# Prologue of the AdaLN + bit-linear FFN kernel: summing the ternary w2 on the TensorEngine, and rescheduling the first up, down and relu steps

A Trainium2 kernel in raw Bass, reviewed for correctness before it was run.

## The reference

~~~python
import numpy as np
import jax
import jax.numpy as jnp
def _softmax(x, axis=-1):
    return jax.nn.softmax(x, axis=axis)
def _gelu(x):
    return jax.nn.gelu(x, approximate=True)
def _silu(x):
    return jax.nn.silu(x)
def _sigmoid(x):
    return jax.nn.sigmoid(x)
def _layernorm(x, axis=-1, eps=1e-05):
    m = jnp.mean(x, axis=axis, keepdims=True)
    v = jnp.var(x, axis=axis, keepdims=True)
    return (x - m) / jnp.sqrt(v + eps)
def _scatter_add(tgt, idx, src, axis=0):
    return tgt.at[idx].add(src)
def _segment_sum(src, seg, n):
    return jax.ops.segment_sum(src, seg, n)
kernel_name = 'mk_adaln_ffn_d1_seqx_r4_2a9412'
def setup_inputs(seed: int=0):
    np.random.seed(seed)
    _w = jnp.asarray
    def _rec_inputs():
        import jax
        import jax.numpy as jnp
        _rk = jax.random.key(seed)
        x = -0.000125 + 0.9999 * jax.random.normal(jax.random.fold_in(_rk, 1), (2, 1024, 256), jnp.float32)
        _lenS = 1024 - jax.random.randint(jax.random.fold_in(_rk, 7), (2,), 0, max(1, 1024 // 4) + 1, jnp.int32)
        _lenS2 = 1024 - jax.random.randint(jax.random.fold_in(_rk, 8), (2,), 0, max(1, 1024 // 4) + 1, jnp.int32)
        cond_512 = 0.0061147 + 1.02565 * jax.random.normal(jax.random.fold_in(_rk, 11), (2, 128), jnp.float32)
        return (x, cond_512)
    x, cond_512 = _rec_inputs()
    def _L0_cond_setup():
        import jax, jax.numpy as jnp
        import numpy as np
        B, S, D, H, C = (8, 1024, 256, 64, 128)
        INIT_RANGE = 0.01
        key = jax.random.key(seed)
        ks = jax.random.split(key, 6)
        return {'hidden_states': jax.random.normal(ks[0], (B, S, D), dtype=jnp.float32), 'conditions': jax.random.normal(ks[1], (B, C), dtype=jnp.float32), 'down_project': jax.random.normal(ks[2], (D, H), dtype=jnp.float32) * INIT_RANGE, 'down_gamma': jax.random.normal(ks[3], (C, H), dtype=jnp.float32), 'down_beta': jnp.zeros((C, H), dtype=jnp.float32), 'up_project': jax.random.normal(ks[4], (H, D), dtype=jnp.float32) * INIT_RANGE, 'up_gamma': jax.random.normal(ks[5], (C, D), dtype=jnp.float32), 'up_beta': jnp.zeros((C, D), dtype=jnp.float32)}
    _L0_cond_all = _L0_cond_setup()
    _L0_cond_in = {k: v for k, v in _L0_cond_all.items() if k in ('down_project', 'down_gamma', 'down_beta', 'up_project', 'up_gamma', 'up_beta')}
    del _L0_cond_all
    def _L0_ffn_setup():
        import jax, jax.numpy as jnp
        import numpy as np
        EPS = 1e-05
        def rmsnorm(x):
            return x * jax.lax.rsqrt(jnp.mean(x * x, axis=-1, keepdims=True) + EPS)
        def act_quant(x):
            scale = 127.0 / jnp.clip(jnp.max(jnp.abs(x), axis=-1, keepdims=True), 1e-05)
            q = jnp.clip(jnp.round(x * scale), -128.0, 127.0) / scale
            return x + jax.lax.stop_gradient(q - x)
        def weight_quant(w):
            scale = 1.0 / jnp.clip(jnp.mean(jnp.abs(w)), 1e-05)
            q = jnp.clip(jnp.round(w * scale), -1.0, 1.0) / scale
            return w + jax.lax.stop_gradient(q - w)
        def bitlinear(x, w, b):
            xq = act_quant(rmsnorm(x))
            wq = weight_quant(w)
            return jnp.einsum('bsd,fd->bsf', xq, wq) + b
        key = jax.random.key(seed)
        k0, k1, k2 = jax.random.split(key, 3)
        B, S, D, F = (2, 2048, 256, 1024)
        x = jax.random.normal(k0, (B, S, D), dtype=jnp.float32)
        w1 = jax.random.normal(k1, (F, D), dtype=jnp.float32) * (1.0 / np.sqrt(D))
        b1 = jnp.zeros((F,), dtype=jnp.float32)
        w2 = jax.random.normal(k2, (D, F), dtype=jnp.float32) * (1.0 / np.sqrt(F))
        b2 = jnp.zeros((D,), dtype=jnp.float32)
        return {'x': x, 'w1': w1, 'b1': b1, 'w2': w2, 'b2': b2}
    _L0_ffn_all = _L0_ffn_setup()
    _L0_ffn_in = {k: v for k, v in _L0_ffn_all.items() if k in ('w1', 'b1', 'w2', 'b2')}
    del _L0_ffn_all
    return {'x': x, 'cond_512': cond_512, 'L0_cond_down_project': _L0_cond_in['down_project'], 'L0_cond_down_gamma': _L0_cond_in['down_gamma'], 'L0_cond_down_beta': _L0_cond_in['down_beta'], 'L0_cond_up_project': _L0_cond_in['up_project'], 'L0_cond_up_gamma': _L0_cond_in['up_gamma'], 'L0_cond_up_beta': _L0_cond_in['up_beta'], 'L0_ffn_w1': _L0_ffn_in['w1'], 'L0_ffn_b1': _L0_ffn_in['b1'], 'L0_ffn_w2': _L0_ffn_in['w2'], 'L0_ffn_b2': _L0_ffn_in['b2']}
def reference(x, cond_512, L0_cond_down_project, L0_cond_down_gamma, L0_cond_down_beta, L0_cond_up_project, L0_cond_up_gamma, L0_cond_up_beta, L0_ffn_w1, L0_ffn_b1, L0_ffn_w2, L0_ffn_b2):
    import jax
    import jax.numpy as jnp
    def _L0_cond_ref(hidden_states, conditions, down_project, down_gamma, down_beta, up_project, up_gamma, up_beta):
        import jax, jax.numpy as jnp
        import numpy as np
        B, S, D, H, C = (8, 1024, 256, 64, 128)
        INIT_RANGE = 0.01
        dg = conditions @ down_gamma
        db = conditions @ down_beta
        ug = conditions @ up_gamma
        ub = conditions @ up_beta
        w_down = down_project[None, :, :] * dg[:, None, :] + db[:, None, :]
        down = jnp.einsum('bsd,bdh->bsh', hidden_states, w_down)
        act = jax.nn.relu(down)
        w_up = up_project[None, :, :] * ug[:, None, :] + ub[:, None, :]
        up = jnp.einsum('bsh,bhd->bsd', act, w_up)
        return up + hidden_states
    def _L0_ffn_ref(x, w1, b1, w2, b2):
        import jax, jax.numpy as jnp
        import numpy as np
        EPS = 1e-05
        def rmsnorm(x):
            return x * jax.lax.rsqrt(jnp.mean(x * x, axis=-1, keepdims=True) + EPS)
        def act_quant(x):
            scale = 127.0 / jnp.clip(jnp.max(jnp.abs(x), axis=-1, keepdims=True), 1e-05)
            q = jnp.clip(jnp.round(x * scale), -128.0, 127.0) / scale
            return x + jax.lax.stop_gradient(q - x)
        def weight_quant(w):
            scale = 1.0 / jnp.clip(jnp.mean(jnp.abs(w)), 1e-05)
            q = jnp.clip(jnp.round(w * scale), -1.0, 1.0) / scale
            return w + jax.lax.stop_gradient(q - w)
        def bitlinear(x, w, b):
            xq = act_quant(rmsnorm(x))
            wq = weight_quant(w)
            return jnp.einsum('bsd,fd->bsf', xq, wq) + b
        h = bitlinear(x, w1, b1)
        h = jax.nn.gelu(h, approximate=False)
        return bitlinear(h, w2, b2)
    x = x + _L0_ffn_ref(_L0_cond_ref(x, cond_512, L0_cond_down_project, L0_cond_down_gamma, L0_cond_down_beta, L0_cond_up_project, L0_cond_up_gamma, L0_cond_up_beta), L0_ffn_w1, L0_ffn_b1, L0_ffn_w2, L0_ffn_b2)
    return x
_drawn_inputs = setup_inputs
def setup_inputs(seed=0):
    import zlib
    import numpy as np
    out = dict(_drawn_inputs(seed))
    spreads = {'L0_cond_down_beta': (0.0, 0.349),
     'L0_cond_up_beta': (0.0, 0.1),
     'L0_ffn_b1': (0.0, 0.1),
     'L0_ffn_b2': (0.0, 0.1)}
    factors = {'L0_cond_down_project': 8.0,
     'L0_cond_down_gamma': 8.0,
     'L0_cond_up_project': 4.16,
     'L0_cond_up_gamma': 3.907}
    for name, (base, spread) in spreads.items():
        noise = np.random.default_rng([zlib.crc32(name.encode()), seed]).standard_normal(out[name].shape)
        drawn = base * np.exp(spread * noise) if base else spread * noise
        out[name] = jnp.asarray(drawn.astype(out[name].dtype))
    for name, factor in factors.items():
        out[name] = (out[name] * factor).astype(out[name].dtype)
    return out
~~~

## The kernel before

This version passed the check below.

~~~python
import concourse.bass as bass
from concourse import mybir
from contextlib import ExitStack
P = 128
SLOTS = 2
PAIRS = 8
D, H, F = 256, 64, 1024
DK, FK = D // P, F // P
HALF = 512
Q_MAX, EPS, TINY = 127.0, 1e-5, 1e-5
ROUND = 12582912.0
OFFSET = 1536.0
MAGIC = ROUND + 0x6600
FIRST_LOOPED, LAST_LOOPED = 1, PAIRS - 4
def adaln_ffn(nc, x_tok, x_dim, down_pack, up_pack, w1_t, w2_t, b1_rows, b2_rows, out):
    F32, F16, BF16 = mybir.dt.float32, mybir.dt.float16, mybir.dt.bfloat16
    ALU, ACT, AX = mybir.AluOpType, mybir.ActivationFunctionType, mybir.AxisListType
    with ExitStack() as ctx:
        def sb(name, shape, dt=F32):
            return ctx.enter_context(nc.sbuf_tensor(name, shape, dt))
        def pb(name, shape, dt=F32):
            return ctx.enter_context(nc.psum_tensor(name, shape, dt))
        def sem(name):
            return ctx.enter_context(nc.semaphore(name))
        x = sb("x", [P, PAIRS, SLOTS, D])
        xd = sb("xd", [P, PAIRS, DK, SLOTS, P])
        y = sb("y", [P, PAIRS, SLOTS, D])
        g = sb("g", [P, PAIRS, SLOTS, F])
        dpk = sb("dpk", [P, 2 + 2 * H + DK * H])
        upk = sb("upk", [P, 3 * D])
        cond = sb("cond", [P, SLOTS, P])
        wd = sb("wd", [P, SLOTS, DK, H])
        wu_gamma = sb("wu_gamma", [P, D])
        wu = sb("wu", [P, SLOTS, D])
        act = sb("act", [P, PAIRS, P])
        act_now = sb("act_now", [P, P])
        w1 = sb("w1", [P, DK, F])
        w2 = sb("w2", [P, FK, D])
        w1q = sb("w1q", [P, DK, F], F16)
        w2q = sb("w2q", [P, FK, D], F16)
        w2s = sb("w2s", [P, FK // 2, D], F16)
        b1f = sb("b1f", [P, F])
        b2 = sb("b2", [P, D])
        q1 = sb("q1", [P, SLOTS, D])
        q2 = sb("q2", [P, SLOTS, F])
        q1t = sb("q1t", [P, SLOTS, DK, P], F16)
        q2t = sb("q2t", [P, SLOTS, FK, P], F16)
        inv = sb("inv", [P, SLOTS, P], BF16)
        invt = sb("invt", [P, SLOTS, P], BF16)
        junk = sb("junk", [P, SLOTS, F], BF16)
        junk_y = sb("junk_y", [P, SLOTS, D], BF16)
        ident = sb("ident", [P, P], F16)
        identb = sb("identb", [P, P], BF16)
        ones = sb("ones", [P, P])
        round_col = sb("round_col", [P, 1])
        neg_offset = sb("neg_offset", [P, P], F16)
        NS = 2 * SLOTS
        neg_half = sb("neg_half", [P, NS])
        ms = sb("ms", [P, NS])
        mx = sb("mx", [P, NS])
        var = sb("var", [P, NS])
        rms = sb("rms", [P, NS])
        top = sb("top", [P, NS])
        step = sb("step", [P, NS])
        scale = sb("scale", [P, NS])
        m = sb("m", [P, NS])
        ws = sb("ws", [P, NS])
        iws = sb("iws", [P, NS])
        deq = sb("deq", [P, PAIRS + 2, NS])
        rest = sb("rest", [P, 3, SLOTS])
        asum = sb("asum", [P, 4])
        h0 = pb("h0", [P, F])
        h1 = pb("h1", [P, F])
        h_ps = [h0, h1]
        q2t_ps = pb("q2t_ps", [P, FK, P], F16)
        out_ps = pb("out_ps", [P, SLOTS, D])
        up_ps = pb("up_ps", [P, SLOTS, D])
        q1t_ps = pb("q1t_ps", [P, 2 * HALF], F16)
        q1t_view = q1t_ps[:, 0:SLOTS * DK * P].rearrange("p (s k t) -> p s k t", s=SLOTS, k=DK)
        invt_view = q1t_ps[:, HALF:HALF + SLOTS * P].bitcast(BF16).rearrange("p (s t) -> p s t", s=SLOTS)
        dcond_ps = h0[:, 0:SLOTS * 2 * H].rearrange("p (s a n) -> p s a n", s=SLOTS, a=2)
        ucond_ps = h1[:, 0:2 * D]
        wsum_ps = q1t_ps[:, 0:2].bitcast(F32)
        q2t_flat = q2t_ps[:, :, :].rearrange("p k t -> p (k t)").bitcast(F32)
        out_flat = out_ps[:, :, :].rearrange("p s n -> p (s n)")
        GROUPS = [(0, 1, h0[:, HALF:HALF + P]), (1, 1, q2t_flat[:, 0:P]), (2, 2, q2t_flat[:, 0:2 * P]),
                  (4, 4, out_flat[:, 0:4 * P])]
        dpk_in, upk_in, w1_in, w2_in = sem("dpk_in"), sem("upk_in"), sem("w1_in"), sem("w2_in")
        b1_zero, b1_in, b2_in = sem("b1_zero"), sem("b1_in"), sem("b2_in")
        x_in = [sem(f"x_in{i}") for i in range(len(GROUPS))]
        xd_in = [sem(f"xd_in{i}") for i in range(len(GROUPS))]
        pool_set, dve_set = sem("pool_set"), sem("dve_set")
        ident_set = sem("ident_set")
        cond_set, dcond_done, ucond_done = sem("cond_set"), sem("dcond_done"), sem("ucond_done")
        wd_scaled, wd_ready, wu_scaled, wu_ready = sem("wd_scaled"), sem("wd_ready"), sem("wu_scaled"), sem("wu_ready")
        down_done, act_ready = sem("down_done"), sem("act_ready")
        asum_act, asum_dve = sem("asum_act"), sem("asum_dve")
        wsum_done, ws_ready, iws_ready = sem("wsum_done"), sem("ws_ready"), sem("iws_ready")
        w_round_act = sem("w_round_act")
        w1_round, w1_low, w1_ready = sem("w1_round"), sem("w1_low"), sem("w1_ready")
        w2_round, w2_low, w2_ready = sem("w2_round"), sem("w2_low"), sem("w2_ready")
        w2s_step = sem("w2s_step")
        b1_rest, round_set = sem("b1_rest"), sem("round_set")
        act_copied, up_done, y_ready, xb_ready = sem("act_copied"), sem("up_done"), sem("y_ready"), sem("xb_ready")
        ysq_done, ymax_done = sem("ysq_done"), sem("ymax_done")
        gsq_done, gmax_done = sem("gsq_done"), sem("gmax_done")
        var_done, rms_done, top_done, step_done = sem("var_done"), sem("rms_done"), sem("top_done"), sem("step_done")
        deq_done, scale_done, m_ready = sem("deq_done"), sem("scale_done"), sem("m_ready")
        inv_done, inv_part = sem("inv_done"), sem("inv_part")
        inv_ready = sem("inv_ready")
        q1_ready, q1t_done = sem("q1_ready"), sem("q1t_done")
        q1t_ready, invt_ready = sem("q1t_ready"), sem("invt_ready")
        ffn1_done = [sem(f"ffn1_done{s}") for s in range(SLOTS)]
        gelu_done = [sem(f"gelu_done{s}") for s in range(SLOTS)]
        q2_ready = [sem(f"q2_ready{s}") for s in range(SLOTS)]
        q2t_done = [sem(f"q2t_done{s}") for s in range(SLOTS)]
        q2t_ready = [sem(f"q2t_ready{s}") for s in range(SLOTS)]
        ffn2_done = [sem(f"ffn2_done{s}") for s in range(SLOTS)]
        out_ready, stored = sem("out_ready"), sem("stored")
        passed = sem("passed")
        def exists(k):
            return not isinstance(k, int) or 0 <= k < PAIRS
        def wait(eng, semaphore, count):
            if not isinstance(count, int) or count > 0:
                eng.wait_ge(semaphore, count)
        def apart(eng):
            eng.sem_inc(passed, 1)
        def run(eng, step_of, before=lambda j: None):
            for j in range(-3, FIRST_LOOPED):
                before(j)
                step_of(j)
            before(FIRST_LOOPED)
            with eng.Fori(FIRST_LOOPED, LAST_LOOPED + 1) as j:
                step_of(j)
            for j in range(LAST_LOOPED + 1, PAIRS + 1):
                step_of(j)
        def low_half(words):
            return words.bitcast(F16).rearrange("p (n two) -> p n two", two=2)[:, :, 0]
        def upper_half(words):
            return words.bitcast(BF16).rearrange("p (n two) -> p n two", two=2)[:, :, 1]
        block = ctx.enter_context(nc.Block())
        @block.sync
        def _(sp):
            def load_group(n):
                at, count, _ = GROUPS[n]
                sp.dma_start(xd[:, at:at + count], x_dim[:, at:at + count]).then_inc(xd_in[n], 16)
                sp.dma_start(x[:, at:at + count], x_tok[:, at:at + count]).then_inc(x_in[n], 16)
            sp.dma_start(dpk[:], down_pack).then_inc(dpk_in, 16)
            sp.dma_start(upk[:], up_pack).then_inc(upk_in, 16)
            sp.wait_ge(b1_zero, 1)
            sp.dma_start(b1f[64:67, :], b1_rows).then_inc(b1_in, 16)
            load_group(0)
            sp.dma_start(w1[:], w1_t).then_inc(w1_in, 16)
            load_group(1)
            sp.dma_start(w2[:], w2_t).then_inc(w2_in, 16)
            load_group(2)
            sp.dma_start(b2[:], b2_rows).then_inc(b2_in, 16)
            load_group(3)
            def store(j):
                if exists(j - 1):
                    sp.wait_ge(out_ready, j)
                    sp.dma_start(out[:, j - 1], x[:, j - 1]).then_inc(stored, 16)
            run(sp, store)
            sp.wait_ge(stored, 16 * PAIRS)
        @block.tensor
        def _(pe):
            def conditioning():
                pe.wait_ge(cond_set, 1)
                for s in range(SLOTS):
                    mm = pe.matmul(dcond_ps[:, s].rearrange("p a n -> p (a n)"), cond[:, s, :], dpk[:, 2:2 + 2 * H],
                                   start=True, stop=True)
                mm.then_inc(dcond_done, 1)
                pe.wait_ge(upk_in, 16)
                for s in range(SLOTS):
                    mm = pe.matmul(ucond_ps[H * s:H * (s + 1), :], cond[:, s, 0:H], upk[:, 0:2 * D],
                                   start=True, stop=True)
                mm.then_inc(ucond_done, 1)
            def down(n):
                at, count, bank = GROUPS[n]
                pe.wait_ge(xd_in[n], 16)
                pe.wait_ge(wd_ready, 1)
                for k in range(DK):
                    for s in range(SLOTS):
                        mm = pe.matmul(bank[H * s:H * (s + 1), :], wd[:, s, k, :], xd[:, at:at + count, k, s, :],
                                       start=(k == 0), stop=(k == DK - 1))
                mm.then_inc(down_done, 1)
            def weight_sum(n):
                pe.wait_ge(asum_act, n + 1)
                pe.wait_ge(asum_dve, n + 1)
                for k in range(2):
                    mm = pe.matmul(wsum_ps, ones[:, :], asum[:, 2 * n + k:2 * n + k + 1], start=(k == 0), stop=(k == 1))
                mm.then_inc(wsum_done, 1)
            def up(k):
                wait(pe, act_copied, k + 1)
                wait(pe, y_ready, k)
                if isinstance(k, int) and k == 0:
                    pe.wait_ge(wu_ready, 1)
                pe.matmul(up_ps[:, :, :].rearrange("p s n -> p (s n)"), act_now[:, :],
                          wu[:, :, :].rearrange("p s n -> p (s n)"), start=True, stop=True).then_inc(up_done, 1)
            def transpose_q1(k):
                wait(pe, q1_ready, k + 1)
                wait(pe, inv_ready, k + 1)
                wait(pe, q1t_ready, k)
                wait(pe, invt_ready, k)
                for s in range(SLOTS):
                    for c in range(DK):
                        pe.transpose(q1t_view[:, s, c, :], low_half(q1[:, s, P * c:P * (c + 1)]), ident[:, :])
                for s in range(SLOTS):
                    mm = pe.transpose(invt_view[:, s, :], inv[:, s, :], identb[:, :])
                mm.then_inc(q1t_done, 1)
            def first_layer(j, s):
                wait(pe, q1t_ready, j + 1)
                wait(pe, invt_ready, j + 1)
                wait(pe, gelu_done[s], j)
                for c in range(DK):
                    if isinstance(j, int) and j == 0:
                        pe.wait_ge(w1_ready, c + 1)
                    for n in range(F // HALF):
                        cols = slice(HALF * n, HALF * (n + 1))
                        pe.matmul(h_ps[s][:, cols], q1t[:, s, c, :], w1q[:, c, cols], start=(c == 0), stop=False)
                if isinstance(j, int) and j == 0:
                    pe.wait_ge(b1_rest, 2)
                for n in range(F // HALF):
                    cols = slice(HALF * n, HALF * (n + 1))
                    mm = pe.matmul(h_ps[s][:, cols], invt[:, s, :], upper_half(b1f[:, cols]), start=False, stop=True)
                mm.then_inc(ffn1_done[s], 1)
            def transpose_q2(j, s):
                wait(pe, q2_ready[s], j + 1)
                wait(pe, q2t_ready[1 - s], j if s == 0 else j + 1)
                for c in range(FK):
                    mm = pe.transpose(q2t_ps[:, c, :], low_half(q2[:, s, P * c:P * (c + 1)]), ident[:, :])
                mm.then_inc(q2t_done[s], 1)
            def second_layer(j, s):
                wait(pe, q2t_ready[s], j + 1)
                wait(pe, out_ready, j)
                if isinstance(j, int) and j == 0 and s == 0:
                    pe.wait_ge(w2_ready, 2)
                    pe.wait_ge(w2s_step, 3)
                pe.matmul(out_ps[:, s, :], neg_offset[:, :], w2s[:, 0, :], start=True, stop=False)
                for c in range(FK):
                    mm = pe.matmul(out_ps[:, s, :], q2t[:, s, c, :], w2q[:, c, :], start=False, stop=(c == FK - 1))
                mm.then_inc(ffn2_done[s], 1)
            def before(j):
                if j == -3:
                    pe.wait_ge(dpk_in, 16)
                    conditioning()
                    down(0)
                if j == -2:
                    down(1)
                    weight_sum(0)
                if j == -1:
                    pe.wait_ge(ws_ready, 1)
                    pe.wait_ge(ident_set, 2)
                if j == 0:
                    down(2)
                    weight_sum(1)
                    up(2)
                    down(3)
                    pe.wait_ge(ws_ready, 2)
            def iteration(j):
                if exists(j + 1):
                    transpose_q1(j + 1)
                if exists(j - 1):
                    transpose_q2(j - 1, 0)
                if not isinstance(j, int) or j in (-3, 0) or (j > 0 and exists(j + 3)):
                    up(j + 3)
                if isinstance(j, int) and j == -1:
                    up(1)
                if exists(j + 1):
                    first_layer(j + 1, 0)
                if exists(j - 1):
                    transpose_q2(j - 1, 1)
                if exists(j + 1):
                    first_layer(j + 1, 1)
                if exists(j - 1):
                    second_layer(j - 1, 0)
                    second_layer(j - 1, 1)
            run(pe, iteration, before)
        @block.scalar
        def _(a):
            a.wait_ge(b1_zero, 1)
            for b in range(2):
                a.dma_start(b1f[32 * b:32 * b + 3, :], b1_rows).then_inc(b1_in, 16)
            a.preload_act_table(ACT.Gelu)
            def relu(n):
                at, count, bank = GROUPS[n]
                a.wait_ge(down_done, n + 1)
                if n == 0:
                    a.activation(act_now[:, :], bank, ACT.Relu).then_inc(act_copied, 1)
                else:
                    a.activation(act[:, at:at + count, :].rearrange("p i t -> p (i t)"), bank, ACT.Relu)\
                        .then_inc(act_ready, 1)
            def round_weights(n, raw, col):
                a.wait_ge(iws_ready, n + 1)
                a.activation(raw, raw, ACT.Identity, bias=round_col[:, 0:1], scale=iws[:, col:col + 1])\
                    .then_inc(w_round_act, 1)
            def gelu(j, s):
                wait(a, ffn1_done[s], j + 1)
                wait(a, deq_done, j + 1)
                apart(a)
                a.activation(g[:, j, s, :], h_ps[s][:, :], ACT.Gelu, scale=deq[:, j, SLOTS + s:SLOTS + s + 1])\
                    .then_inc(gelu_done[s], 1)
            def square_g(j, s):
                wait(a, gelu_done[s], j + 1)
                wait(a, var_done, j + 2)
                apart(a)
                a.activation(junk[:, s, :], g[:, j, s, :], ACT.Square, scale=F ** -0.5,
                             accum_out=ms[:, s:s + 1]).then_inc(gsq_done, 1)
            def square_y(k):
                wait(a, y_ready, k + 1)
                wait(a, var_done, k)
                apart(a)
                for s in range(SLOTS):
                    last = a.activation(junk_y[:, s, :], y[:, k, s, :], ACT.Square, scale=D ** -0.5,
                                        accum_out=ms[:, SLOTS + s:SLOTS + s + 1])
                last.then_inc(ysq_done, 1)
            def copy_q1t(k):
                wait(a, q1t_done, k + 1)
                wait(a, ffn1_done[1], k)
                a.activation(q1t[:, :, :, :].rearrange("p s k t -> p (s k t)"), q1t_ps[:, 0:SLOTS * DK * P],
                             ACT.Copy, bias=-OFFSET).then_inc(q1t_ready, 1)
                a.activation(invt[:, :, :], invt_view, ACT.Copy).then_inc(invt_ready, 1)
            def copy_q2t(j, s):
                wait(a, q2t_done[s], j + 1)
                wait(a, ffn2_done[s], j)
                a.activation(q2t[:, s].rearrange("p k t -> p (k t)").bitcast(F32), q2t_flat, ACT.Copy)\
                    .then_inc(q2t_ready[s], 1)
            def before(j):
                if j == -3:
                    relu(0)
                if j == -2:
                    a.wait_ge(w1_in, 16)
                    a.activation(junk[:, 0, :], w1[:, 0, :], ACT.Abs, accum_out=asum[:, 0:1]).then_inc(asum_act, 1)
                    square_y(0)
                    relu(1)
                if j == -1:
                    a.wait_ge(round_set, 1)
                    a.wait_ge(asum_dve, 1)
                    round_weights(0, w1[:, 1, :], SLOTS)
                if j == 0:
                    a.wait_ge(w2_in, 16)
                    a.activation(junk[:, 1, :], w2[:, 0:FK // 2].rearrange("p k n -> p (k n)"), ACT.Abs,
                                 accum_out=asum[:, 2:3]).then_inc(asum_act, 1)
                    square_y(1)
            def iteration(j):
                if exists(j):
                    gelu(j, 0)
                    gelu(j, 1)
                if isinstance(j, int) and j == 0:
                    relu(2)
                    a.wait_ge(asum_dve, 2)
                    round_weights(1, w2[:, FK // 2:].rearrange("p k n -> p (k n)"), 0)
                    relu(3)
                if exists(j + 2) and not (isinstance(j, int) and j < 0):
                    square_y(j + 2)
                if exists(j):
                    square_g(j, 0)
                if exists(j + 1):
                    copy_q1t(j + 1)
                if exists(j - 1):
                    copy_q2t(j - 1, 0)
                if exists(j):
                    square_g(j, 1)
                if exists(j - 1):
                    copy_q2t(j - 1, 1)
            run(a, iteration, before)
        @block.vector
        def _(v):
            def conditioned_weights():
                dproj = dpk[:, 2 + 2 * H:].rearrange("p (k n) -> p k n", k=DK)
                v.wait_ge(dcond_done, 1)
                for s in range(SLOTS):
                    v.tensor_tensor(wd[:, s], dproj, dcond_ps[:, s, 0, :].unsqueeze(1).broadcast_to([P, DK, H]),
                                    ALU.mult).then_inc(wd_scaled, 1)
                v.wait_ge(wd_scaled, SLOTS)
                for s in range(SLOTS):
                    last = v.tensor_tensor(wd[:, s], wd[:, s],
                                           dcond_ps[:, s, 1, :].unsqueeze(1).broadcast_to([P, DK, H]), ALU.add)
                last.then_inc(wd_ready, 1)
                v.wait_ge(ucond_done, 1)
                v.tensor_tensor(wu_gamma[:, :], upk[:, 2 * D:], ucond_ps[:, 0:D], ALU.mult).then_inc(wu_scaled, 1)
                v.wait_ge(wu_scaled, 1)
                for s in range(SLOTS):
                    rows = slice(H * s, H * (s + 1))
                    last = v.tensor_tensor(wu[rows, s, :], wu_gamma[rows, :], ucond_ps[rows, D:2 * D], ALU.add)
                last.then_inc(wu_ready, 1)
            def weight_scale(n, cols):
                v.wait_ge(wsum_done, n + 1)
                v.tensor_scalar(ws[:, cols], wsum_ps.broadcast_to([P, SLOTS]), 1.0 / (D * F), TINY, ALU.mult, ALU.max)\
                    .then_inc(ws_ready, 1)
                v.wait_ge(ws_ready, n + 1)
                v.reciprocal(iws[:, cols], ws[:, cols]).then_inc(iws_ready, 1)
            def round_weights(n, raw, scale_col, rounded):
                v.wait_ge(iws_ready, n + 1)
                v.tensor_scalar(raw, raw, scale_col, ROUND, ALU.mult, ALU.add).then_inc(rounded, 1)
            def ternary(n, raw, q, rounded, low, ready):
                for k in range(2):
                    v.wait_ge(rounded if k == 0 else w_round_act, 1 if k == 0 else n + 1)
                    v.tensor_scalar(q[k], raw[k], -ROUND, -1.0, ALU.add, ALU.max).then_inc(low, 1)
                for k in range(2):
                    v.wait_ge(low, k + 1)
                    v.tensor_scalar(q[k], q[k], 1.0, None, ALU.min).then_inc(ready, 1)
            def quantise_g(j, s):
                wait(v, m_ready, j + 3)
                wait(v, q2t_done[s], j)
                v.tensor_scalar(q2[:, s, :], g[:, j, s, :], m[:, s:s + 1], MAGIC, ALU.mult, ALU.add)\
                    .then_inc(q2_ready[s], 1)
            def quantise_y(k):
                wait(v, m_ready, k + 1)
                wait(v, q1t_done, k)
                for s in range(SLOTS):
                    last = v.tensor_scalar(q1[:, s, :], y[:, k, s, :], m[:, SLOTS + s:SLOTS + s + 1], MAGIC,
                                           ALU.mult, ALU.add)
                last.then_inc(q1_ready, 1)
            def largest_g(j, s):
                wait(v, gelu_done[s], j + 1)
                wait(v, top_done, j + 2)
                apart(v)
                v.tensor_reduce(mx[:, s:s + 1], g[:, j, s, :], AX.X, ALU.max, apply_absolute_value=True)\
                    .then_inc(gmax_done, 1)
            def combine(j):
                wait(v, ffn2_done[1], j + 1)
                wait(v, xb_ready, j + 1)
                wait(v, deq_done, j + 3)
                for s in range(SLOTS):
                    last = v.scalar_tensor_tensor(x[:, j, s, :], out_ps[:, s, :], deq[:, j + 2, s:s + 1], x[:, j, s, :],
                                                  ALU.mult, ALU.add)
                last.then_inc(out_ready, 1)
            def add_x(k):
                wait(v, up_done, k + 1)
                v.tensor_tensor(y[:, k], up_ps[:, :, :], x[:, k], ALU.add).then_inc(y_ready, 1)
            def largest_y(k):
                wait(v, y_ready, k + 1)
                wait(v, top_done, k)
                apart(v)
                v.tensor_reduce(mx[:, SLOTS:NS], y[:, k], AX.X, ALU.max, apply_absolute_value=True)\
                    .then_inc(ymax_done, 1)
            def invert_step(c, cols):
                wait(v, step_done, c + 1)
                wait(v, inv_done, min(c, PAIRS) if isinstance(c, int) else c)
                v.reciprocal(scale[:, cols], step[:, cols]).then_inc(scale_done, 1)
            def multiplier(c, cols):
                wait(v, scale_done, c + 1)
                v.tensor_tensor(m[:, cols], rms[:, cols], scale[:, cols], ALU.mult).then_inc(m_ready, 1)
            def before(j):
                if j == -3:
                    v.memset(b1f[:], 0.0).then_inc(b1_zero, 1)
                    v.memset(wu[:], 0.0)
                    v.memset(round_col[:], ROUND).then_inc(round_set, 1)
                    v.memset(ones[:], 1.0).then_inc(dve_set, 1)
                    v.wait_ge(dpk_in, 16)
                    v.tensor_copy(cond[:, :, :], dpk[:, 0:2].unsqueeze(2).broadcast_to([P, SLOTS, P]))\
                        .then_inc(cond_set, 1)
                    v.wait_ge(upk_in, 16)
                    v.wait_ge(dve_set, 1)
                    conditioned_weights()
                    v.wait_ge(x_in[0], 16)
                if j == -2:
                    largest_y(0)
                    weight_scale(0, slice(SLOTS, NS))
                    round_weights(0, w1[:, 0, :], iws[:, SLOTS:SLOTS + 1], w1_round)
                    invert_step(0, slice(SLOTS, NS))
                    multiplier(0, slice(SLOTS, NS))
                    quantise_y(0)
                    ternary(0, [w1[:, k, :] for k in range(DK)], [w1q[:, k, :] for k in range(DK)],
                            w1_round, w1_low, w1_ready)
                    v.wait_ge(x_in[1], 16)
                if j == -1:
                    v.wait_ge(w2_in, 16)
                    v.tensor_reduce(asum[:, 3:4], w2[:, FK // 2:].rearrange("p k n -> p (k n)"), AX.X, ALU.add,
                                    apply_absolute_value=True).then_inc(asum_dve, 1)
                    invert_step(1, slice(SLOTS, NS))
                    multiplier(1, slice(SLOTS, NS))
                    weight_scale(1, slice(0, SLOTS))
                    quantise_y(1)
                if j == 0:
                    w2_halves = [w2[:, k].rearrange("p k n -> p (k n)")
                                 for k in (slice(0, FK // 2), slice(FK // 2, FK))]
                    w2q_halves = [w2q[:, k].rearrange("p k n -> p (k n)")
                                  for k in (slice(0, FK // 2), slice(FK // 2, FK))]
                    round_weights(1, w2_halves[0], iws[:, 0:1], w2_round)
                    v.wait_ge(x_in[2], 16)
                    add_x(2)
                    largest_y(2)
                    ternary(1, w2_halves, w2q_halves, w2_round, w2_low, w2_ready)
                if j == 1:
                    v.wait_ge(x_in[3], 16)
            def iteration(j):
                cols = slice(0 if exists(j) else SLOTS, NS if exists(j + 2) else SLOTS)
                filling = isinstance(j, int) and j < 0
                if isinstance(j, int) and j in (-3, -2):
                    add_x(j + 3)
                    if j == -3:
                        v.wait_ge(w1_in, 16)
                        v.tensor_reduce(asum[:, 1:2], w1[:, 1, :], AX.X, ALU.add, apply_absolute_value=True)\
                            .then_inc(asum_dve, 1)
                    else:
                        largest_y(j + 3)
                elif not isinstance(j, int) or (j > 0 and exists(j + 3)):
                    add_x(j + 3)
                    largest_y(j + 3)
                if (exists(j) or exists(j + 2)) and not filling:
                    invert_step(j + 2, cols)
                    multiplier(j + 2, cols)
                if exists(j + 2) and not filling:
                    quantise_y(j + 2)
                if exists(j):
                    quantise_g(j, 0)
                    quantise_g(j, 1)
                if isinstance(j, int) and j == 0:
                    add_x(3)
                    largest_y(3)
                if exists(j - 1):
                    combine(j - 1)
                if exists(j + 1):
                    largest_g(j + 1, 0)
                    largest_g(j + 1, 1)
            run(v, iteration, before)
        @block.gpsimd
        def _(p):
            def copy_act(k):
                wait(p, up_done, k)
                apart(p)
                p.tensor_copy(act_now[:, :], act[:, k, :]).then_inc(act_copied, 1)
            def add_b2(j):
                wait(p, y_ready, j + 1)
                p.tensor_tensor(x[:, j], x[:, j], b2[:, :].unsqueeze(1).broadcast_to([P, SLOTS, D]), ALU.add)\
                    .then_inc(xb_ready, 1)
            def chain(j, cols):
                c = j + 2
                if exists(j):
                    wait(p, gsq_done, SLOTS * j + SLOTS)
                if exists(j + 2):
                    wait(p, ysq_done, j + 3)
                apart(p)
                p.tensor_scalar(var[:, cols], ms[:, cols], EPS, None, ALU.add).then_inc(var_done, 1)
                wait(p, var_done, c + 1)
                wait(p, m_ready, c)
                p.tensor_tensor(rms[:, cols], var[:, cols], neg_half[:, cols], ALU.pow).then_inc(rms_done, 1)
                wait(p, rms_done, c + 1)
                if exists(j):
                    wait(p, gmax_done, SLOTS * j + SLOTS)
                if exists(j + 2):
                    wait(p, ymax_done, j + 3)
                p.tensor_tensor(top[:, cols], rms[:, cols], mx[:, cols], ALU.mult).then_inc(top_done, 1)
                wait(p, top_done, c + 1)
                wait(p, scale_done, c)
                apart(p)
                p.tensor_scalar(step[:, cols], top[:, cols], TINY, 1.0 / Q_MAX, ALU.max, ALU.mult)\
                    .then_inc(step_done, 1)
                wait(p, step_done, c + 1)
                if isinstance(j, int) and j == -2:
                    p.wait_ge(ws_ready, 1)
                if isinstance(j, int) and j == 0:
                    p.wait_ge(ws_ready, 2)
                p.tensor_tensor(deq[:, c, cols], step[:, cols], ws[:, cols], ALU.mult).then_inc(deq_done, 1)
            def inverse_parts(k):
                def spread(a):
                    return inv[:, :, :].rearrange("p s (b c) -> p s b c", c=32)[:, :, 0:3, a]
                def wide(column):
                    return column.unsqueeze(2).broadcast_to([P, SLOTS, 3])
                wait(p, scale_done, k + 1)
                if isinstance(k, int) and k == 0:
                    p.wait_ge(iws_ready, 1)
                p.tensor_tensor(rest[:, 0, :], scale[:, SLOTS:NS], iws[:, SLOTS:NS], ALU.mult).then_inc(inv_done, 1)
                wait(p, inv_done, k + 1)
                wait(p, q1t_done, k)
                apart(p)
                p.tensor_copy(spread(0), wide(rest[:, 0, :])).then_inc(inv_part, 1)
                wait(p, inv_part, 3 * k + 1)
                p.tensor_tensor(rest[:, 1, :], rest[:, 0, :], spread(0)[:, :, 0], ALU.subtract).then_inc(inv_part, 1)
                wait(p, inv_part, 3 * k + 2)
                apart(p)
                p.tensor_copy(spread(1), wide(rest[:, 1, :])).then_inc(inv_part, 1)
                wait(p, inv_part, 3 * k + 3)
                p.tensor_tensor(spread(2), wide(rest[:, 1, :]), spread(1), ALU.subtract).then_inc(inv_ready, 1)
            def before(j):
                if j == -3:
                    p.memset(neg_half[:], -0.5)
                    p.memset(neg_offset[:], -OFFSET)
                    p.memset(inv[:], 0.0)
                    p.memset(ident[:], 0.0)
                    p.memset(identb[:], 0.0).then_inc(pool_set, 1)
                    p.wait_ge(pool_set, 1)
                    for i in (ident, identb):
                        p.affine_select(out=i[:, :], in_=i[:, :], compare_op=ALU.not_equal, fill=1.0, base=0,
                                        pattern=[[-1, P]], channel_multiplier=1).then_inc(ident_set, 1)
                    p.wait_ge(b1_in, 48)
                    for n, rows in enumerate((slice(0, 64), slice(0, 32))):
                        if n:
                            p.wait_ge(b1_rest, n)
                        p.tensor_tensor(b1f[rows, :], b1f[rows, :], upper_half(b1f[rows, :]), ALU.subtract)\
                            .then_inc(b1_rest, 1)
                if j == -1:
                    p.wait_ge(act_ready, 1)
                    copy_act(1)
                if j == 0:
                    p.wait_ge(act_ready, 2)
                    copy_act(2)
                    p.wait_ge(b2_in, 16)
                if j == 1:
                    p.wait_ge(act_ready, 3)
            def iteration(j):
                cols = slice(0 if exists(j) else SLOTS, NS if exists(j + 2) else SLOTS)
                if isinstance(j, int) and j == 0:
                    copy_act(3)
                    add_b2(0)
                elif not (isinstance(j, int) and j < 0):
                    if exists(j + 3):
                        copy_act(j + 3)
                    if exists(j):
                        add_b2(j)
                if exists(j) or exists(j + 2):
                    chain(j, cols)
                if exists(j + 2):
                    inverse_parts(j + 2)
                if isinstance(j, int) and j == 0:
                    p.wait_ge(w2_ready, 2)
                    p.tensor_tensor(w2s[:, 0:4], w2q[:, 0:4], w2q[:, 4:8], ALU.add).then_inc(w2s_step, 1)
                    p.wait_ge(w2s_step, 1)
                    p.tensor_tensor(w2s[:, 0:2], w2s[:, 0:2], w2s[:, 2:4], ALU.add).then_inc(w2s_step, 1)
                    p.wait_ge(w2s_step, 2)
                    p.tensor_tensor(w2s[:, 0:1], w2s[:, 0:1], w2s[:, 1:2], ALU.add).then_inc(w2s_step, 1)
            run(p, iteration, before)
def kernel(**inputs):
    import numpy as np
    import concourse.bacc as bacc
    from concourse.bass_utils import run_bass_kernel_spmd
    a = {name: np.asarray(value) for name, value in inputs.items()}
    tok = a["x"].reshape(SLOTS, PAIRS, P, D)
    rows = {
        "x_tok": tok.transpose(2, 1, 0, 3),
        "x_dim": tok.reshape(SLOTS, PAIRS, P, DK, P).transpose(4, 1, 3, 0, 2),
        "down_pack": np.concatenate([
            a["cond_512"].T, a["L0_cond_down_gamma"], a["L0_cond_down_beta"],
            a["L0_cond_down_project"].reshape(DK, P, H).transpose(1, 0, 2).reshape(P, DK * H)], axis=1),
        "up_pack": np.concatenate([
            a["L0_cond_up_gamma"], a["L0_cond_up_beta"], np.concatenate([a["L0_cond_up_project"]] * SLOTS)], axis=1),
        "w1_t": a["L0_ffn_w1"].reshape(F, DK, P).transpose(2, 1, 0),
        "w2_t": a["L0_ffn_w2"].reshape(D, FK, P).transpose(2, 1, 0),
        "b1_rows": np.broadcast_to(a["L0_ffn_b1"], (3, F)),
        "b2_rows": np.broadcast_to(a["L0_ffn_b2"], (P, D)),
    }
    nc = bacc.Bacc("TRN2", target_bir_lowering=False, num_devices=1)
    arrays, args = {}, []
    for name, value in rows.items():
        arrays[name] = np.ascontiguousarray(value)
        args.append(nc.dram_tensor(name, value.shape, mybir.dt.float32, kind="ExternalInput").ap())
    args.append(nc.dram_tensor("out", (P, PAIRS, SLOTS, D), mybir.dt.float32, kind="ExternalOutput").ap())
    adaln_ffn(nc, *args)
    got = run_bass_kernel_spmd(nc, [arrays], core_ids=[0]).results[0]["out"]
    return got.transpose(2, 1, 0, 3).reshape(SLOTS, PAIRS * P, D)
~~~

## The change

The column sums of the ternary second-layer weights, which cancel the 1536 offset in the transposed activations, move from three GpSimd adds to eight accumulating identity matmuls into `out_ps`. One Vector copy then brings the sum to an fp16 `w2s`. The second down-projection now goes by relu straight into `act_now`, so GpSimd starts copying only at pair 2. The last down group, its relu, `up(1)`, `up(2)`, `up(3)` and the copy of the second `q1t` are reordered so that the engines fill the pipeline sooner.

~~~diff
--- before.py
+++ after.py
@@ -37,9 +37,9 @@
         w1 = sb("w1", [P, DK, F])
         w2 = sb("w2", [P, FK, D])
         w1q = sb("w1q", [P, DK, F], F16)
         w2q = sb("w2q", [P, FK, D], F16)
-        w2s = sb("w2s", [P, FK // 2, D], F16)
+        w2s = sb("w2s", [P, D], F16)
         b1f = sb("b1f", [P, F])
         b2 = sb("b2", [P, D])
         q1 = sb("q1", [P, SLOTS, D])
         q2 = sb("q2", [P, SLOTS, F])
@@ -98,9 +98,9 @@
         wsum_done, ws_ready, iws_ready = sem("wsum_done"), sem("ws_ready"), sem("iws_ready")
         w_round_act = sem("w_round_act")
         w1_round, w1_low, w1_ready = sem("w1_round"), sem("w1_low"), sem("w1_ready")
         w2_round, w2_low, w2_ready = sem("w2_round"), sem("w2_low"), sem("w2_ready")
-        w2s_step = sem("w2s_step")
+        w2s_summed, w2s_ready = sem("w2s_summed"), sem("w2s_ready")
         b1_rest, round_set = sem("b1_rest"), sem("round_set")
         act_copied, up_done, y_ready, xb_ready = sem("act_copied"), sem("up_done"), sem("y_ready"), sem("xb_ready")
         ysq_done, ymax_done = sem("ysq_done"), sem("ymax_done")
         gsq_done, gmax_done = sem("gsq_done"), sem("gmax_done")
@@ -234,10 +234,10 @@
                 wait(pe, q2t_ready[s], j + 1)
                 wait(pe, out_ready, j)
                 if isinstance(j, int) and j == 0 and s == 0:
                     pe.wait_ge(w2_ready, 2)
-                    pe.wait_ge(w2s_step, 3)
-                pe.matmul(out_ps[:, s, :], neg_offset[:, :], w2s[:, 0, :], start=True, stop=False)
+                    pe.wait_ge(w2s_ready, 1)
+                pe.matmul(out_ps[:, s, :], neg_offset[:, :], w2s[:, :], start=True, stop=False)
                 for c in range(FK):
                     mm = pe.matmul(out_ps[:, s, :], q2t[:, s, c, :], w2q[:, c, :], start=False, stop=(c == FK - 1))
                 mm.then_inc(ffn2_done[s], 1)
             def before(j):
@@ -253,26 +253,33 @@
                     pe.wait_ge(ident_set, 2)
                 if j == 0:
                     down(2)
                     weight_sum(1)
-                    up(2)
-                    down(3)
                     pe.wait_ge(ws_ready, 2)
+                if j == 1:
+                    pe.wait_ge(act_ready, 2)
+                    pe.wait_ge(w2_ready, 2)
+                    for c in range(FK):
+                        mm = pe.matmul(out_ps[:, 0, :], ident[:, :], w2q[:, c, :], start=(c == 0), stop=(c == FK - 1))
+                    mm.then_inc(w2s_summed, 1)
             def iteration(j):
                 if exists(j + 1):
                     transpose_q1(j + 1)
                 if exists(j - 1):
                     transpose_q2(j - 1, 0)
-                if not isinstance(j, int) or j in (-3, 0) or (j > 0 and exists(j + 3)):
+                if isinstance(j, int) and j == 0:
+                    up(2)
+                elif exists(j + 3) and not (isinstance(j, int) and j == -1):
                     up(j + 3)
-                if isinstance(j, int) and j == -1:
-                    up(1)
                 if exists(j + 1):
                     first_layer(j + 1, 0)
                 if exists(j - 1):
                     transpose_q2(j - 1, 1)
                 if exists(j + 1):
                     first_layer(j + 1, 1)
+                if isinstance(j, int) and j == 0:
+                    down(3)
+                    up(3)
                 if exists(j - 1):
                     second_layer(j - 1, 0)
                     second_layer(j - 1, 1)
             run(pe, iteration, before)
@@ -284,9 +291,10 @@
             a.preload_act_table(ACT.Gelu)
             def relu(n):
                 at, count, bank = GROUPS[n]
                 a.wait_ge(down_done, n + 1)
-                if n == 0:
+                if n < 2:
+                    wait(a, up_done, n)
                     a.activation(act_now[:, :], bank, ACT.Relu).then_inc(act_copied, 1)
                 else:
                     a.activation(act[:, at:at + count, :].rearrange("p i t -> p (i t)"), bank, ACT.Relu)\
                         .then_inc(act_ready, 1)
@@ -341,22 +349,24 @@
                     a.wait_ge(w2_in, 16)
                     a.activation(junk[:, 1, :], w2[:, 0:FK // 2].rearrange("p k n -> p (k n)"), ACT.Abs,
                                  accum_out=asum[:, 2:3]).then_inc(asum_act, 1)
                     square_y(1)
+                if j == 1:
+                    relu(3)
             def iteration(j):
                 if exists(j):
                     gelu(j, 0)
                     gelu(j, 1)
                 if isinstance(j, int) and j == 0:
                     relu(2)
+                    copy_q1t(1)
                     a.wait_ge(asum_dve, 2)
                     round_weights(1, w2[:, FK // 2:].rearrange("p k n -> p (k n)"), 0)
-                    relu(3)
                 if exists(j + 2) and not (isinstance(j, int) and j < 0):
                     square_y(j + 2)
                 if exists(j):
                     square_g(j, 0)
-                if exists(j + 1):
+                if exists(j + 1) and not (isinstance(j, int) and j == 0):
                     copy_q1t(j + 1)
                 if exists(j - 1):
                     copy_q2t(j - 1, 0)
                 if exists(j):
@@ -482,8 +492,10 @@
                     v.wait_ge(x_in[2], 16)
                     add_x(2)
                     largest_y(2)
                     ternary(1, w2_halves, w2q_halves, w2_round, w2_low, w2_ready)
+                    v.wait_ge(w2s_summed, 1)
+                    v.tensor_copy(w2s[:, :], out_ps[:, 0, :]).then_inc(w2s_ready, 1)
                 if j == 1:
                     v.wait_ge(x_in[3], 16)
             def iteration(j):
                 cols = slice(0 if exists(j) else SLOTS, NS if exists(j + 2) else SLOTS)
@@ -590,17 +602,14 @@
                         if n:
                             p.wait_ge(b1_rest, n)
                         p.tensor_tensor(b1f[rows, :], b1f[rows, :], upper_half(b1f[rows, :]), ALU.subtract)\
                             .then_inc(b1_rest, 1)
-                if j == -1:
+                if j == 0:
                     p.wait_ge(act_ready, 1)
-                    copy_act(1)
-                if j == 0:
-                    p.wait_ge(act_ready, 2)
                     copy_act(2)
                     p.wait_ge(b2_in, 16)
                 if j == 1:
-                    p.wait_ge(act_ready, 3)
+                    p.wait_ge(act_ready, 2)
             def iteration(j):
                 cols = slice(0 if exists(j) else SLOTS, NS if exists(j + 2) else SLOTS)
                 if isinstance(j, int) and j == 0:
                     copy_act(3)
@@ -613,15 +622,8 @@
                 if exists(j) or exists(j + 2):
                     chain(j, cols)
                 if exists(j + 2):
                     inverse_parts(j + 2)
-                if isinstance(j, int) and j == 0:
-                    p.wait_ge(w2_ready, 2)
-                    p.tensor_tensor(w2s[:, 0:4], w2q[:, 0:4], w2q[:, 4:8], ALU.add).then_inc(w2s_step, 1)
-                    p.wait_ge(w2s_step, 1)
-                    p.tensor_tensor(w2s[:, 0:2], w2s[:, 0:2], w2s[:, 2:4], ALU.add).then_inc(w2s_step, 1)
-                    p.wait_ge(w2s_step, 2)
-                    p.tensor_tensor(w2s[:, 0:1], w2s[:, 0:1], w2s[:, 1:2], ALU.add).then_inc(w2s_step, 1)
             run(p, iteration, before)
 def kernel(**inputs):
     import numpy as np
     import concourse.bacc as bacc
~~~

## The check

The check is the build for the chip, then a run in the instruction-level simulator with its race detector on. The run must end, and the outputs must be finite and agree with the reference within bounds. The ways it can end:

A. it passes
B. a data race: two accesses to the same memory (SBUF, PSUM or DRAM) that nothing orders, a PSUM bank conflict among them
C. a semaphore race: a wait that different increments can meet, or an increment or clear that is not ordered with a wait and can change what the wait sees
D. deadlock or hang: instructions wait on each other for ever, whether the build finds the cycle, the simulator stops, or the run times out
E. NaN or inf turns up in an output or on the way
F. wrong values: finite, but they differ from the reference by more than the check allows
G. a read of memory that was never written or still holds another tile's data, or an access out of bounds
H. the build refuses the kernel: no space, an operand or instruction that the hardware rules do not allow, or a check of the builder such as low-precision accumulation
I. the chip stops the program with an error

## The review, before the run

**Least trusted place: `w2s` into `second_layer`.** The guard `if isinstance(j, int) and j == 0 and s == 0` never fires. `second_layer(0, ·)` runs at trip j=1, the first trip of `Fori(1, 5)`, where `j - 1` is not an int. So `pe.wait_ge(w2s_ready, 1)` is never emitted, and something else must order the copy before the read.
- Vector issues `v.tensor_copy(w2s[:, :], out_ps[:, 0, :])` in `before(0)`, ahead of `quantise_g(0, 0)` in `iteration(0)`.
- PE waits `q2_ready[0] >= 1` in `transpose_q2(0, 0)`, before `second_layer(0, 0)`. That increment comes from a later instruction of the same in-order Vector queue.
- The passing version already relies on this rule: one `last.then_inc(wd_ready, 1)` covers two writes. Its `w2s_step` wait was dead in the same way.
- The same path orders the Vector read of `out_ps` before PE overwrites it.

**`out_ps` bank.** The order is PE `down(3)`, ACT `relu(3)`, PE identity sum, Vector copy, PE `second_layer`. PE waits `act_ready >= 2` before the sum. Only `relu(2)` and `relu(3)` now raise `act_ready`, so 2 means `relu(3)`. Vector waits `w2s_summed`.

**Deadlock: Vector now blocks in `before(0)` on PE `before(1)`.** PE needs the following first.
- `transpose_q1(1)` needs `q1_ready` 2, from Vector `before(-1)`, and `inv_ready` 2, from GpSimd `iteration(-1)`.
- `up(2)` needs `act_copied` 3: `relu(2)`, then `copy_act(2)`.
- `first_layer(1, ·)` needs `q1t_ready` 2, which ACT `copy_q1t(1)` gives right after `relu(2)`, and `gelu_done` 1.
- `up(3)` needs `act_copied` 4 and `y_ready` 3. `add_x(2)` stands before Vector's new wait.
- `w2_ready` 2 comes from `ternary(1)`, also before that wait. It needs `w_round_act` 2 from ACT, which needs `iws_ready` 2 from Vector `before(-1)`.
- `relu(3)` follows `square_y(2)` (`y_ready` 3, `var_done` 2) and `square_g(0, ·)` (`var_done` 2). Chains c=0 and c=1 give `var_done` 2.

None of these needs Vector's `iteration(0)`, so there is no cycle.

**`act_now`.** `relu(1)` waits `up_done >= 1`, so `up(0)` has read the buffer. `up(1)` waits `act_copied >= 2`. `copy_act(2)` waits `up_done >= 2`, so GpSimd's increment cannot stand in for ACT's. `copy_act` now reads `act` rows 2 to 7 only, and `relu(2)` and `relu(3)` write exactly those.

**Counts.** `up` runs for k = 0 (j=-3), 1 (j=-2), 2 and 3 (j=0), and 4 to 7 (loop): once each, in order. `down` runs 0, 1, 2, 3, which matches the `down_done` waits. `copy_q1t(1)` runs once, because the generic call is skipped at j=0.

**Other banks.**
- `q2t_ps`: `down(2)` follows `up(1)`, whose `act_copied` 2 means `relu(1)` has read the bank. `transpose_q2(0, 0)` follows `up(2)`, hence `relu(2)`.
- `q1t_ps`: `weight_sum(1)` waits `asum_act` 2, raised after `copy_q1t(0)`. `pe.wait_ge(ws_ready, 2)` still stands before `transpose_q1(1)`.
- `up_ps`: every `up(k)` waits `y_ready >= k`.

**Weights and operands.** PE waits `w2_ready` 2 explicitly before reading all of `w2q`. `ident` was waited for in `before(-1)`. The operands are fp16 128×128 and 128×256, with an fp32 output of half a bank.

**Numerics.** The entries are in {-1, 0, 1}. A sum of eight is an integer of magnitude at most 8, exact in fp32 and fp16, so `w2s` holds the same values as before. `start=(c == 0)` opens the group, and the later `second_layer` groups start afresh, as the Trainium skill's page on PSUM requires.

**Resources.** There is one more semaphore (about 80 in all), a smaller `w2s` and unchanged PSUM. That nobody waits on `w2s_ready` is harmless here; `passed` already has no waiter.

Chances: A 87%, B 5%, C 1%, D 3%, E 0.5%, F 1%, G 0.5%, H 1.5%, I 0.5%.
Forecast: A

## The result

The version passed the check.

## Why

The run shows only that the version passes. What follows is read from the code.

**`w2s` before `second_layer`.** `pe.wait_ge(w2s_ready, 1)` sits under `isinstance(j, int) and j == 0`. `run` first calls `second_layer` for pair 0 in the first `Fori` trip, where `j - 1` is not a Python int, so the wait is not emitted. The order comes from elsewhere.
- Vector issues `v.tensor_copy(w2s[:, :], out_ps[:, 0, :])` in `before(0)`.
- After it, in the same queue, stand `invert_step(2)`, `multiplier(2)`, `quantise_y(2)` and `quantise_g(0, 0)`. The last of these raises `q2_ready[0]`.
- PE waits for that count in `transpose_q2`, ahead of `second_layer`.

Had the copy been put in Vector's `before(1)`, the count would no longer cover it. PE could then have read `w2s` unwritten, or overwritten `out_ps` during the copy (not run).

**`out_ps` as scratch.** `down(3)` fills the bank, `relu(3)` reads it, and the identity sum then restarts it with `start=(c == 0)`. `pe.wait_ge(act_ready, 2)` in PE's `before(1)` holds the sum back. Only `relu(2)` and `relu(3)` raise `act_ready` now, so 2 means that `relu(3)` has finished. Without this line nothing else shown orders the two: `up(3)` waits on `copy_act(3)`, which asks for no more than `act_ready` 1, and `w2_ready` 2 rests on ACT's `round_weights(1, ...)`, which precedes `relu(3)`. That would be a bank race (not run).

**Vector waiting on a later PE stage.** Vector's `before(0)` waits for `w2s_summed` from PE's `before(1)`. PE gets there if nothing up to the end of the sum needs Vector beyond that wait, directly or through another engine.
- `up(3)` needs `y_ready` 3. `add_x(2)` stands before the wait.
- The sum needs `w2_ready` 2. `ternary(1)` also stands before it.
- `first_layer(1, ·)` needs `q1t_ready` 2. `copy_q1t(1)` now runs before ACT's `round_weights(1, ...)`.
- `relu(3)` follows `square_y(2)` and `square_g(0, ·)`, which need `var_done` 2, from the chains with c = 0 and c = 1.

Placing the new wait before `add_x(2)` or `ternary(1)` would have closed a cycle (not run).

**`act_now`.** `relu(0)` and `relu(1)` raise `act_copied` to 1 and 2, and GpSimd continues from 3. `relu(1)` is safe twice over. Besides `wait(a, up_done, n)`, `down_done` 2 comes from `down(1)`, which PE issues after `up(0)`. `up` runs once for each k from 0 to 7, in order.

**Numbers.** Each entry of `w2q` is -1, 0 or 1. A sum of eight is an integer of magnitude at most 8, which fp16 holds exactly. The offset correction is unchanged.

**Not settled.** No run leaves out a wait, so none shows which orderings are necessary. Whether the new schedule is faster is not shown.

## On a chip

No run on a chip is shown. The Trainium skill's page on the VectorE reports that a Vector op directly behind another can read the first one's output stale, and that one op in between removes this. Here several Vector ops stand between the `w2s` copy and the increment PE waits on, which favours the order but does not prove it on silicon.

## The review in hindsight

The forecast was right. The deciding step was to notice that the guard "never fires" and then to look for another path, instead of calling a race at once. It found that path in queue order: the copy is issued "ahead of `quantise_g(0, 0)` in `iteration(0)`", whose `q2_ready[0]` PE waits on.

The second deciding step was the list of what PE needs before `before(1)`. It placed `add_x(2)` and `ternary(1)` ahead of Vector's new wait and so ruled out a cycle.

One passage could be fuller. On `act_now` it credits only the `up_done` wait for the safety of `relu(1)`. PE's own order already gives it through `down_done` 2, so that wait is not the only thing that carries the place. This did not affect the forecast.

## What to carry to other kernels

When a wait sits under a test that the loop index is a Python int, work out whether the first real use falls inside the hardware loop. If it does, the wait is not emitted for that use, and the order must be found elsewhere. When a PSUM bank is borrowed as scratch, check that the count awaited names the last reader of the previous contents. When an engine waits on a later stage of another, list everything that stage needs, through other engines too, and check that whatever the waiting engine itself produces for it stands before the new wait.
